# A change to a kernel

A Trainium2 kernel in raw Bass for eight cores. Each change is traced through the code before it is run; then its result is given, and at the end why.

## The inputs

From the reference program:

~~~python
kernel_name = 'mk_adj_seq_d4_adj_r2_3fea8d'
~~~

The reference program's inputs, by name, type and shape, before any split over the cores:

~~~text
x: float32 [8, 1024, 256]
adj: int32 [8, 1024, 1024]
L0_gnn_ln1_g: float32 [256]
L0_gnn_ln1_b: float32 [256]
L0_gnn_ln2_g: float32 [256]
L0_gnn_ln2_b: float32 [256]
L0_gnn_wq: float32 [256, 256]
L0_gnn_bq: float32 [256]
L0_gnn_wk: float32 [256, 256]
L0_gnn_bk: float32 [256]
L0_gnn_wv: float32 [256, 256]
L0_gnn_bv: float32 [256]
L0_gnn_wo: float32 [256, 256]
L0_gnn_bo: float32 [256]
L0_gnn_w1: float32 [256, 1024]
L0_gnn_b1: float32 [1024]
L0_gnn_w2: float32 [1024, 256]
L0_gnn_b2: float32 [256]
L1_gnn_W: float32 [512, 256]
L1_gnn_b: float32 [256]
L1_gnn_gamma: float32 [256]
L1_gnn_beta: float32 [256]
L2_gnn_Wq: float32 [256, 256]
L2_gnn_Wk: float32 [256, 256]
L2_gnn_Wv: float32 [256, 256]
L2_gnn_Wo: float32 [256, 256]
L2_gnn_bo: float32 [256]
L2_gnn_gamma: float32 [256]
L2_gnn_beta: float32 [256]
L3_gnn_Wq: float32 [2, 128, 256]
L3_gnn_bq: float32 [2, 128]
L3_gnn_Wk: float32 [2, 128, 256]
L3_gnn_bk: float32 [2, 128]
L3_gnn_Wc: float32 [2, 256, 256]
L3_gnn_ln_g: float32 [2, 256]
L3_gnn_ln_b: float32 [2, 256]
~~~

## The kernel

This version passes the check below. Parts that the changes do not touch are left out, as marked.

~~~python
import concourse.bass as bass
from concourse import mybir
from contextlib import ExitStack
F32 = mybir.dt.float32
F32R = mybir.dt.float32r
I32 = mybir.dt.int32
ALU = mybir.AluOpType
ACT = mybir.ActivationFunctionType
P = 128
D = 256
DC = D // P
BIG = 1.0e30
# ... lines 13 to 15 left out
class Preload:
    def __init__(self, nc, ctx, N, w1, w2, w_fold, w_dir, gamma, beta, b1, b2):
# ... lines 18 to 23 left out
        self.count = 16 * (3 + len(w_fold) + len(self.rows))
# ... lines 25 to 43 left out
class FirstNorm:
    def __init__(self, nc, ctx, x, z, tiles):
        def sb(name, shape):
            return ctx.enter_context(nc.sbuf_tensor(f"first_{name}", shape, F32))
# ... lines 48 to 71 left out
class AttentionWeights:
    def __init__(self, nc, ctx, tag, wq, wk, wv, wo, bq, bk, bo, gamma, beta, score_scale, preload=None):
        def sb(name, shape, dt=F32):
            return ctx.enter_context(nc.sbuf_tensor(f"{tag}_{name}", shape, dt))
# ... lines 76 to 103 left out
    def tensor(self, pe, banks):
        pe.wait_ge(self.preload.loaded, self.preload.count)
# ... lines 106 to 131 left out
def attention_layers(nc, consts, x_in, x_other, out, stored, mask, xT, weights, N):
    T = N // P
    HALF = 512
    L = len(weights)
    RING = 3
# ... lines 137 to 149 left out
    with nc.cleanup_on_exit(), ExitStack() as ctx:
        def sb(name, shape, dt=F32):
            return ctx.enter_context(nc.sbuf_tensor(f"att_{name}", shape, dt))
        def pb(name, shape):
            return ctx.enter_context(nc.psum_tensor(f"att_{name}", shape, F32))
        def sem(name):
            return nc.alloc_semaphore(name=f"att_{name}")
        ident, small = consts
# ... lines 158 to 175 left out
        ring = [ps_p[:], ps_t[:, 0:HALF], ps_t[:, HALF:2 * HALF]]
# ... lines 177 to 239 left out
        def _(act):
            def high(l, i):
                kind, n, w = order[l][i], base[l] + i, weights[l]
                act.wait_ge(proj_full, n + 1)
                ps = ring[n % RING]
# ... lines 245 to 285 left out
        def _(pe):
# ... lines 287 to 290 left out
            def fill(l, i):
                kind, n, w, j = order[l][i], base[l] + i, weights[l], order[l][i][1]
                ps = ring[n % RING]
                if n >= RING:
                    pe.wait_ge(proj_lo, n - RING + 1)
                if l > 0 and 0 < i < RING:
                    pe.wait_ge(exp_done, 2 * l * T)
                s = slice(j * HALF, (j + 1) * HALF)
                if kind[0] == "X":
# ... lines 300 to 303 left out
                    for c in range(DC):
                        for r in range(2):
                            mm = pe.transpose(ps[:, (2 * c + r) * P:(2 * c + r + 1) * P],
                                              xs[l % 2][:, 2 * j + r, c * P:(c + 1) * P], ident[:])
# ... lines 308 to 338 left out
            def turn(g):
# ... lines 340 to 342 left out
                for h in range(2):
                    if g > 0:
                        pe.wait_ge(exp_done, 2 * (g - 1) + h + 1)
                    for k in range(h * T // 2, (h + 1) * T // 2):
                        mm = pe.transpose(ps_t[:, k * P:(k + 1) * P], score[g % 2][:, k * P:(k + 1) * P], ident[:])
# ... lines 348 to 378 left out
        def _(dve):
# ... lines 380 to 383 left out
            def low(l, i):
                kind, n, w = order[l][i], base[l] + i, weights[l]
                dve.wait_ge(proj_hi, n + 1)
                ps = ring[n % RING]
# ... lines 388 to 481 left out
def direction_layer(nc, tag, consts, nextT, x_tok, x_new, adj, mask, adjT, w_parts, bias, gamma, beta, N):
# ... lines 483 to 485 left out
    RING = 4
    HALF = 512
    NEXT = TURNED_BEFORE // 2
    with nc.cleanup_on_exit(), ExitStack() as ctx:
        def sb(name, shape, dt=F32):
            return ctx.enter_context(nc.sbuf_tensor(f"{tag}_{name}", shape, dt))
        def pb(name, shape):
            return ctx.enter_context(nc.psum_tensor(f"{tag}_{name}", shape, F32))
# ... lines 494 to 497 left out
        ident, small = consts
# ... lines 499 to 508 left out
        ring = [pb(f"ring{i}", [P, HALF]) for i in range(RING)]
# ... lines 510 to 518 left out
        def parts_of(n):
            ps = ring[n % RING][:]
# ... lines 521 to 590 left out
        def _(pe):
# ... lines 592 to 595 left out
            def turn(n, src, i):
                for c in range(DC):
                    for j in range(2):
                        mm = pe.transpose(ring[n % RING][:, (2 * c + j) * P:(2 * c + j + 1) * P],
                                          src[:, 2 * i + j, c * P:(c + 1) * P], ident[:])
                mm.then_inc(proj_full, 1)
            def turn_next(i):
                pe.wait_ge(proj_lo, NP + i - RING + 1)
# ... lines 604 to 620 left out
            for n in range(NP):
                if n >= RING:
                    pe.wait_ge(proj_lo, n - RING + 1)
                if n < XB:
                    turn(n, x_tok, n)
                else:
                    pe.wait_ge(proj_lo, (n - XB) // 2 + 1)
                    s = slice((n - XB) * P, (n - XB + 1) * P)
                    for c in range(DC):
                        mm = three(ring[n % RING][:].rearrange("p (j n) -> p j n", j=2), xT_hi[:, c, s], xT_lo[:, c, s],
# ... lines 631 to 702 left out
class HeadsBias:
    def __init__(self, nc, ctx, tag, adj, N):
        def sb(name, shape, dt=F32):
            return ctx.enter_context(nc.sbuf_tensor(f"{tag}_{name}", shape, dt))
# ... lines 707 to 732 left out
def heads_project(nc, tag, consts, x_in, x_tok, qT, kT, q_stack, k_stack, qk_in, v, bias, g1, b1, wq, bq, wk, bk, wv, bv, N):
    T = N // P
    HALF = 512
    RING = 7
# ... lines 737 to 742 left out
    with nc.cleanup_on_exit(), ExitStack() as ctx:
        def sb(name, shape, dt=F32):
            return ctx.enter_context(nc.sbuf_tensor(f"{tag}_{name}", shape, dt))
# ... lines 746 to 758 left out
        ident, small = consts
# ... lines 760 to 762 left out
        ring = [ctx.enter_context(nc.psum_tensor(f"{tag}_ring{i}", [P, HALF], F32)) for i in range(RING)]
        ps_c = ctx.enter_context(nc.psum_tensor(f"{tag}_ps_c", [P, HALF], F32))
# ... lines 765 to 776 left out
        @block.sync
        def _(sp):
            for j in range(XQ):
                part = slice(j * T // XQ, (j + 1) * T // XQ)
                sp.dma_start(x_tok[:, part, :], x_t[:, part, :]).then_inc(x_loaded[j], 16)
            for i, w in ((1, wk), (0, wq), (2, wv)):
                sp.dma_start(w_raw[i][:], w.rearrange("(c p) n -> p c n", p=P)).then_inc(w_in[i], 16)
            sp.dma_start(bv_row[:], bv.partition_broadcast(P)).then_inc(bv_in, 16)
            for g in range(2):
                bias.load(sp, g)
            for c in range(DC):
                sp.wait_ge(low, AT["K", c, 1] + 1)
                stack_chunk(sp, k_stack, kT, K_PARTS, qk_in[c], c, slice(0, N))
                sp.wait_ge(low, max(AT["K", c, 1], AT["Q", c, 0]) + 1)
                stack_chunk(sp, q_stack, qT, Q_PARTS, qk_in[c], c, slice(0, EARLY_TILES * P))
        @block.gpsimd
        def _(pool):
            pool.memset(ident[:], 0.0).then_inc(ready, 1)
            for k, value in enumerate((-0.5, -1.0, EPS)):
                pool.memset(small[:, k:k + 1], value).then_inc(ready, 1)
            pool.wait_ge(ready, 4)
            pool.affine_select(out=ident[:], in_=ident[:], compare_op=ALU.not_equal, fill=1.0,
                               base=0, pattern=[[-1, P]], channel_multiplier=1).then_inc(ready, 1)
            for j in range(2):
                half = slice(j * HT, (j + 1) * HT)
                e = [small[:, k:k + 1].to_broadcast([P, HT]) for k in range(3)]
                pool.wait_ge(stats_done, (j + 1) * HT)
                pool.tensor_tensor(ln_c[:, 0, half], mean_var[:, half, 1], e[2], ALU.add).then_inc(rstd_part, 1)
                pool.wait_ge(rstd_part, 3 * j + 1)
                pool.tensor_tensor(ln_c[:, 1, half], ln_c[:, 0, half], e[0], ALU.pow).then_inc(rstd_part, 1)
                pool.wait_ge(rstd_part, 3 * j + 2)
                pool.tensor_tensor(ln_c[:, 3, half], mean_var[:, half, 0], ln_c[:, 1, half], ALU.mult).then_inc(rstd_part, 1)
                pool.wait_ge(rstd_part, 3 * j + 3)
                pool.tensor_tensor(ln_c[:, 2, half], ln_c[:, 3, half], e[1], ALU.mult).then_inc(rstd_done, 1)
            for g in range(2):
                bias.make_bias(pool, g)
        @block.scalar
        def _(act):
            for i, vector in enumerate((g1, b1, bq, bk)):
                act.dma_start(vec_rows[:, i, :], vector.rearrange("(c p) -> c p", p=P)).then_inc(vec_in, 16)
            def normalise(j):
                act.wait_ge(rstd_done, j + 1)
                for t in range(j * HT, (j + 1) * HT):
                    act.activation(z[:, t, :], x_tok[:, t, :], ACT.Identity, bias=ln_c[:, 2, t:t + 1],
                                   scale=ln_c[:, 1, t:t + 1]).then_inc(z_done, 1)
            normalise(0)
            for n, tile in enumerate(SEQ):
                if tile == ("K", 0, 0):
                    normalise(1)
                if tile[0] == "V":
                    continue
                act.wait_ge(full, n + 1)
                if tile[0] == "X":
                    ts = slice(2 * tile[1] * P, (2 * tile[1] + 2) * P)
                    act.activation(zT_hi[:, :, ts], ring[n % RING][:].rearrange("p (c n) -> p c n", c=DC), ACT.Identity).then_inc(high, 1)
                else:
                    kind, m, k = tile
                    if k == 0 and m == 0:
                        act.wait_ge(qk_bias_made, 1 if kind == "K" else 2)
                    s = slice(k * HALF, (k + 1) * HALF)
                    act.activation((qT, kT)[kind == "K"][0][:, m, s], ring[n % RING][:], ACT.Identity,
                                   bias=qk_bias[:, int(kind == "K"), m:m + 1]).then_inc(high, 1)
                if tile in (("Q", 1, 0), ("Q", 1, 1)):
                    for part in range(2):
                        bias.make_edges(act, tile[2], part)
        @block.tensor
        def _(pe):
            def three(out, l_hi, l_lo, r_hi, r_lo, n, last):
                pe.matmul(out, l_hi, r_hi, start=(n == 0), stop=False)
                pe.matmul(out, l_hi, r_lo, start=False, stop=False)
                return pe.matmul(out, l_lo, r_hi, start=False, stop=(n == last))
            def shift_columns(i):
                pe.wait_ge(col_made, 1)
                pe.wait_ge(w_in[i], 16)
                for m in range(DC):
                    for c in range(DC):
                        mm = pe.matmul(ps_c[:, 8 + i * DC + m:9 + i * DC + m],
                                       w_raw[i][:, c, m * P:(m + 1) * P], col[:, 1, c:c + 1], start=(c == 0), stop=(c == DC - 1))
                mm.then_inc(shift_qk, 1)
            def order_columns(i):
# ... lines 857 to 867 stand in the diff
                if n >= RING:
                    pe.wait_ge(low, n - RING + 1)
                if kind == "X":
                    pe.wait_ge(z_done, 2 * tile[1] + 2)
                    for c in range(DC):
                        for r in range(2):
                            mm = pe.transpose(ps[:, (2 * c + r) * P:(2 * c + r + 1) * P],
                                              z[:, 2 * tile[1] + r, c * P:(c + 1) * P], ident[:])
                elif kind == "V":
                    if tile[1] == 0:
                        pe.wait_ge(w_split, 3)
                        pe.wait_ge(wide_made, DC)
                        pe.wait_ge(qk_bias_made, 2)
                        for c in range(DC):
                            mm = pe.matmul(ps_c[:, D:2 * D], shift_wide[:, c, :], w_raw[2][:, c, :], start=(c == 0), stop=(c == DC - 1))
                        mm.then_inc(shift_v, 1)
                    for r in range(2):
                        t = 2 * tile[1] + r
                        ts = slice(t * P, (t + 1) * P)
                        for c in range(DC):
                            mm = three(ps[:, r * D:(r + 1) * D], zT_hi[:, c, ts], zT_lo[:, c, ts], w_hi[2][:, c, :],
                                       w_lo[2][:, c, :], c, DC - 1)
                else:
                    which, m, k = int(kind == "K"), tile[1], tile[2]
                    if m == 0 and k == 0:
                        if which == 1:
                            shift_columns(1)
                            order_columns(1)
                        pe.wait_ge(w_split, 2 - which)
                    pe.wait_ge(low, AT["X", 2 * k + 1] + 1)
                    ws, ts = slice(m * P, (m + 1) * P), slice(k * HALF, (k + 1) * HALF)
                    for c in range(DC):
                        mm = three(ps[:], w_hi[which][:, c, ws], w_lo[which][:, c, ws], zT_hi[:, c, ts], zT_lo[:, c, ts], c, DC - 1)
                mm.then_inc(full, 1)
                if tile == ("K", 0, 0):
                    pe.wait_ge(qk_bias_made, 1)
                    shift_columns(0)
                if tile == ("Q", 0, 0):
                    order_columns(0)
        @block.vector
        def _(dve):
            def statistics(j):
                tiles = range(j * HT, (j + 1) * HT)
                for t in tiles:
                    if t * XQ % T == 0:
                        dve.wait_ge(x_loaded[t * XQ // T], 16)
                    dve.bn_stats(stats[:, t, :], x_tok[:, t, :]).then_inc(stat_part, 1)
                dve.wait_ge(stat_part, (j + 1) * HT)
                for t in tiles:
                    dve.bn_aggr(mean_var[:, t, :], stats[:, t, :]).then_inc(stats_done, 1)
            def high_weights(i):
                dve.wait_ge(w_in[i], 16)
                for c in range(DC):
                    dve.tensor_scalar(w_gain[i][:, c, :], w_raw[i][:, c, :], q_gain[:, c:c + 1] if i == 0 else col[:, 0, c:c + 1],
                                      None, ALU.mult).then_inc(w_scaled, 1)
                dve.wait_ge(w_scaled, DC * (1, 0, 2)[i] + DC)
                dve.tensor_copy(by_head(w_hi[i], i), in_heads(w_gain[i])).then_inc(w_high, 1)
            def low_weights(i):
                dve.wait_ge(w_high, (1, 0, 2)[i] + 1)
                dve.tensor_tensor(by_head(w_lo[i], i), in_heads(w_gain[i]), by_head(w_hi[i], i).bitcast(F32), ALU.subtract).then_inc(w_split, 1)
            def sum_columns(i):
                dve.wait_ge(shift_qk, 2 - i)
                dve.tensor_tensor(qk_sum[:, i, :], ps_c[:, 8 + i * DC:8 + (i + 1) * DC], col[:, 2 + i, :], ALU.add).then_inc(sum_made, 1)
            def bias_columns(i):
                dve.wait_ge(ordered, 2 - i)
                dve.tensor_scalar(qk_bias[:, i, :], ps_c[:, 16 + i * DC:16 + (i + 1) * DC], (SCALE, 1.0)[i], None, ALU.mult).then_inc(qk_bias_made, 1)
            dve.wait_ge(ready, 5)
            dve.tensor_copy(by_dim[:].rearrange("p (d r) -> p r d", r=GROUP), ident[:].rearrange("p (r d) -> p r d", r=GROUP)).then_inc(by_dim_made, 1)
            statistics(0)
            dve.wait_ge(vec_turned, 1)
            dve.tensor_copy(col[:], ps_c[:, 0:4 * DC].rearrange("p (i c) -> p i c", i=4)).then_inc(col_made, 1)
            statistics(1)
            dve.wait_ge(col_made, 1)
            dve.tensor_scalar(q_gain[:], col[:, 0, :], SCALE, None, ALU.mult).then_inc(gain_made, 1)
            for c in range(DC):
                dve.tensor_copy(shift_wide[:, c, :], col[:, 1, c:c + 1].to_broadcast([P, P])).then_inc(wide_made, 1)
            dve.wait_ge(gain_made, 1)
            high_weights(1)
            low_weights(1)
            for n, tile in enumerate(SEQ):
# ... lines 948 to 959 left out
                if tile == ("V", 0):
                    dve.wait_ge(bv_in, 16)
                    dve.wait_ge(shift_v, 1)
                    dve.tensor_tensor(v_bias[:], ps_c[:, D:2 * D], bv_row[:], ALU.add).then_inc(v_bias_made, 1)
# ... lines 964 to 968 left out
                if tile[0] == "X":
                    ts = slice(2 * tile[1] * P, (2 * tile[1] + 2) * P)
                    dve.tensor_tensor(zT_lo[:, :, ts], ring[n % RING][:].rearrange("p (c n) -> p c n", c=DC),
                                      zT_hi[:, :, ts].bitcast(F32), ALU.subtract).then_inc(low, 1)
                elif tile[0] == "V":
                    k = tile[1]
                    dve.tensor_tensor(v[:, 2 * k:2 * k + 2, :, :], ring[n % RING][:].rearrange("p (t h d) -> p t h d", t=2, h=H),
                                      v_bias[:].rearrange("p (h d) -> p h d", h=H).unsqueeze(1).to_broadcast([P, 2, H, HD]),
                                      ALU.add).then_inc(low, 1)
                else:
# ... lines 979 to 983 left out
                    dve.scalar_tensor_tensor(lo[:, m, s], ring[n % RING][:], qk_bias[:, int(kind == "K"), m:m + 1],
# ... lines 985 to 987 left out
def heads_attend(nc, tag, consts, x_res, x_new, qT, kT, q_stack, k_stack, qk_in, v, bias, preload, first_norm, wo, bo, N):
    T = N // P
    HALF = 512
# ... lines 991 to 993 left out
    with nc.cleanup_on_exit(), ExitStack() as ctx:
        def sb(name, shape, dt=F32):
            return ctx.enter_context(nc.sbuf_tensor(f"{tag}_{name}", shape, dt))
        def pb(name, shape):
            return ctx.enter_context(nc.psum_tensor(f"{tag}_{name}", shape, F32))
# ... lines 999 to 1002 left out
        ident = consts[0]
# ... lines 1004 to 1089 left out
        def _(pe):
# ... lines 1091 to 1119 left out
            def turn(n):
                pe.wait_ge(exp_done, n + 1)
                for k in range(2):
                    wait_free("turn", n, k)
                    for c in range(T // 2):
                        at = k * HALF + c * P
                        mm = pe.transpose(bank("turn", n, k)[:, c * P:(c + 1) * P], prob[n % 2][:, at:at + P], ident[:])
# ... lines 1127 to 1148 left out
            def turn_raw(g):
                pe.wait_ge(raw_done, g + 1)
                wait_free("raw", g)
                for c in range(DC):
                    mm = pe.transpose(bank("raw", g)[:, c * P:(c + 1) * P], outT[:, c, :], ident[:])
                mm.then_inc(raw_turned, 1)
            def turn_att(g):
                pe.wait_ge(att_done, g + 1)
                wait_free("att", g)
                for c in range(DC):
                    mm = pe.transpose(bank("att", g)[:, c * P:(c + 1) * P],
                                      att[:].rearrange("p h d -> p (h d)")[:, c * P:(c + 1) * P], ident[:])
# ... lines 1161 to 1250 left out
def mlp_layer(nc, tag, consts, x_tok, x_out, preload, following, w_dir_parts, N):
    HALF = 512
    CT = HALF // P
    NC = N // HALF
    with nc.cleanup_on_exit(), ExitStack() as ctx:
        def sb(name, shape, dt=F32):
            return ctx.enter_context(nc.sbuf_tensor(f"{tag}_{name}", shape, dt))
        def pb(name, shape):
            return ctx.enter_context(nc.psum_tensor(f"{tag}_{name}", shape, F32))
        def sem(name):
            return nc.alloc_semaphore(name=f"{tag}_{name}")
        ident, small = consts
# ... lines 1263 to 1312 left out
        def _(act):
# ... lines 1314 to 1318 left out
            act.wait_ge(preload.loaded, preload.count)
# ... lines 1320 to 1336 left out
        def _(pe):
# ... lines 1338 to 1341 left out
            def turn(c):
# ... lines 1343 to 1345 left out
                for d in range(DC):
                    for t in range(CT):
                        mm = pe.transpose(ps_z[:, d, t * P:(t + 1) * P], src[:, t, d * P:(d + 1) * P], ident[:])
# ... lines 1349 to 1377 left out
        def _(dve):
# ... lines 1379 to 1396 left out
            dve.wait_ge(preload.loaded, preload.count)
# ... lines 1398 to 1423 left out
def graph_net(nc, x, adj, adj_turned, ln1_g, ln1_b, ln2_g, ln2_b, wq0, bq0, wk0, bk0, wv0, bv0, wo0, bo0, w1, b1, w2, b2,
# ... lines 1425 to 1430 left out
    with ExitStack() as tokens:
        x_a, x_b = (tokens.enter_context(nc.sbuf_tensor(f"x_{n}", [P, T, D], F32)) for n in "ab")
        consts = [tokens.enter_context(nc.sbuf_tensor(n, [P, w], F32)) for n, w in (("ident", P), ("small", 3))]
# ... lines 1434 to 1482 left out
~~~

## The check

Each version is built for the chip and then run in the instruction-level simulator with its race detector on. The run must end, and the outputs must be finite and agree with the reference within bounds. A version can fail by a data race, a semaphore race, a deadlock, NaN or inf, wrong values, a read of memory that it has not written, or a refusal by the build. The simulator fills memory that was never written with NaN and refuses most reads of bytes that still belong to an earlier tile.

## Change 1, to the kernel above

~~~diff
--- before.py
+++ after.py
@@ -857,11 +857,16 @@
                 pe.wait_ge(by_dim_made, 1)
                 pe.wait_ge(sum_made, 2 - i)
                 pe.matmul(ps_c[:, 16 + i * DC:16 + (i + 1) * DC], by_dim[:], qk_sum[:, i, :], start=True, stop=True).then_inc(ordered, 1)
+            def keep_busy(count):
+                for i in range(count):
+                    pe.transpose(ring[RING - 1][:, i % 4 * P:(i % 4 + 1) * P], ident[:], ident[:])
             pe.wait_ge(ready, 5)
+            keep_busy(18)
             pe.wait_ge(vec_in, 16 * 4)
             for i in range(4):
                 mm = pe.transpose(ps_c[:, i * DC:(i + 1) * DC], vec_rows[:, i, :], ident[0:DC, 0:DC])
             mm.then_inc(vec_turned, 1)
+            keep_busy(14)
             for n, tile in enumerate(SEQ):
                 kind = tile[0]
                 ps = ring[n % RING]
~~~

### Trace

1. The single hunk, in `heads_project`, on the TensorE queue:
   - It adds `keep_busy(count)`, which transposes `ident[:]` against `ident[:]` into `ring[RING - 1]`, columns `i % 4 * P` to `+P`.
   - It calls `keep_busy(18)` between `pe.wait_ge(ready, 5)` and `pe.wait_ge(vec_in, 16 * 4)`.
   - It calls `keep_busy(14)` after the `vec_turned` increment and before the `SEQ` loop.
   - It touches PSUM tensor `ring6`, SBUF `ident`, and no semaphore.

2. Shapes and bounds. `RING = 7`, so the target is `ring[6]`, `[P, 512]` F32. The index `i % 4` runs 0, 1, 2, 3, giving columns 0:128, 128:256, 256:384 and 384:512. For i = 17 the slice is 128:256; for i = 13 it is also 128:256. Each output is `[128, 128]` fp32, inside one 2 KiB bank. Operands `ident[:]` are `[128, 128]` F32 in SBUF, and other lines use `ident[:]` as the identity with an F32 source of 128 columns, so the form is the same. Input and identity being one tensor means two reads of the same bytes, which conflict with nothing.

3. Is `ident` complete when read? Pool increments `ready` once for the memset of `ident`, three times for the `small` memsets, then waits for 4, then `affine_select` increments to 5. `pe.wait_ge(ready, 5)` stands before `keep_busy(18)`. Value 5 needs all five, the `affine_select` included, so the read is ordered. No printed later line in this function writes `ident`; DVE's `by_dim` copy only reads it.

4. Does another engine touch `ring[6]` during the new writes? At n = 6, ACT passes `act.wait_ge(full, n + 1)`, that is `full >= 7`, unless the tile is "V". `full` rises only by `mm.then_inc(full, 1)` in the loop, after both `keep_busy` calls in PE program order. The Trainium skill's TensorE page states that matmuls start and complete in program order, so the seventh increment follows the completion of every added transpose. DVE's own wait lies in left-out lines 964 to 968; its data comes from the same tile, and those lines are unchanged.

5. Is PE's own write at n = 6 ordered after the added ones? Both are TensorE writes to one bank. The n = 6 write does not make the `low` wait under `n >= RING`, since that is false, and none is needed for an earlier reader, as there is none. PE to PE relies on queue order, and the PSUM page says PSUM writes land in issue order. Row tiles: K = 128 in each case, so both use the full array, not different row tiles. Repeated writes to 0:128 at i = 0, 4, 8 and so on follow the same rule.

6. Accumulation bits. An fp32 transpose leaves `has_written` set on those columns. What comes at n = 6? If it is a transpose, it overwrites as the other X tiles do on later trips. If it is a matmul tile, `three` issues `start=(n == 0)` with c = 0 first, which clears the bank's bits and overwrites. For V, r = 1 starts again in the same bank on its own columns after r = 0 has finished, and nothing later accumulates on r = 0. Leftover identity values cannot enter a sum.

7. Could `ring[6]` share a bank with `ps_c`? Seven rings of 512 fp32 at 2 KiB each, plus `ps_c` of 2 KiB, come to 8 × 2 KiB = 16 KiB, exactly the eight banks. So `ps_c`, which DVE reads after `vec_turned`, stands in a different bank from `ring6`; the second `keep_busy(14)` running beside DVE's `col` copy does not collide.

8. The previous owner of that physical bank: do earlier functions' readers still run? `nc.cleanup_on_exit()` closes each section, and `ps_c` and the other rings are written here without any further wait on an earlier layer. The new write comes after `ready` 5. Whether `heads_project` runs first is in left-out lines; ring writes at n = 0 to 5 lack such a wait as well, but they come after `z_done`, a later event. The order between sections is the job of the context's exit, and the `vec_rows` transposes into `ps_c` were already equally early.

9. Deadlock and counts. No added instruction waits or increments, so `vec_turned` is still reached once by the fourth `vec_rows` transpose, and `full` keeps its numbering. The loop variable `i` inside `keep_busy` is local. `mm` is not reassigned: `mm.then_inc(vec_turned, 1)` comes before the second call.

10. Forecast: the riskiest new access is the `ring[6]` write before tile 6. It is closed by `act.wait_ge(full, n + 1)`, by in-order PE completion and, for `ident`, by `pe.wait_ge(ready, 5)`. The result is never read. The version is expected to pass.

Verdict before the run: it passes the check (chance of passing: 92 in 100).

### Result

The version passed the check. It also gave the right result on a Trainium2 chip.

## Why change 1 passed

A near version failed with a data race:

~~~text
PsumBankConflict: PSUM bank conflict (core 0): DVE READ(proj_ps_c) and the earlier PE WRITE(proj_ps_c) both use PSUM bank 7, partitions 0-31, and nothing orders them: the earlier instruction is PE instruction #36 and engine DVE is only synchronized with PE instructions through #22.
Prior Instruction I-197 :  PE Matmult out=[dt.float32@proj_ps_c_set+384:[[512, 128], [1, 128]]] in=[dt.float32@ident_set:[[128, 128], [1, 128]], dt.float32@ident_set:[[128, 128], [1, 128]]] start_tensor_calc=True stop_tensor_calc=True is_transpose=True tile_size=(128, 128) tile_position=(0, 0) 
[cut]
~~~

From that version to this one:

~~~diff
--- before.py
+++ after.py
@@ -860,5 +860,5 @@
             def keep_busy(count):
                 for i in range(count):
-                    pe.transpose(ps_c[:, D + i % 2 * P:D + (i % 2 + 1) * P], ident[:], ident[:])
+                    pe.transpose(ring[RING - 1][:, i % 4 * P:(i % 4 + 1) * P], ident[:], ident[:])
             pe.wait_ge(ready, 5)
             keep_busy(18)
~~~

The easy place to break is the second call, `keep_busy(14)`. It follows `mm.then_inc(vec_turned, 1)`, which releases DVE to run `dve.tensor_copy(col[:], ps_c[:, 0:4 * DC]...)`. PE is then free to write while DVE reads `ps_c`.

The near version aimed those transposes at `ps_c[:, D + i % 2 * P:...]`. The message counts match: 18 + 4 = 22 PE instructions reach the `vec_turned` increment, and 22 + 14 = 36 is the last transpose. For i = 13 its column is 256 + 128 = 384, the `+384` printed. The message names only the tensor, but the DVE read is that `col` copy: DVE is synchronized only through #22, and every other printed DVE read of `ps_c` first waits for `shift_qk`, `ordered` or `shift_v`, which PE raises after #36. Columns 256 and up do not overlap the 8 read, but the PSUM page states the rule: two engines on the same bank × quadrant collide, whatever the address.

In this version `ring[RING - 1][:, i % 4 * P:...]` is a separate tensor; seven rings and `ps_c`, 2 KiB each, fill the eight banks. The next users of that bank come at tile 6. PE's own write there follows the added ones in order, and ACT, where it reads, waits for `full` 7. `ident` is complete at `pe.wait_ge(ready, 5)`. The chip result was also right.

The trace in hindsight. The forecast was right. Step 7 decided it: eight banks of 2 KiB, so "the second `keep_busy(14)` running beside DVE's `col` copy does not collide"; the near version's failure is that collision.

Step 8 has a false phrase: the `vec_rows` transposes "were already equally early". They follow `pe.wait_ge(vec_in, 16 * 4)`, while `keep_busy(18)` waits only for `ready` 5. Its claim that the writes at n = 0 to 5 "come after `z_done`" rests on `SEQ`, which is left out. Step 4 leaves DVE's wait to left-out lines. The pass settles for the simulator that no earlier section's reader and no DVE read of `ring[6]` conflicts in this kernel.

To carry over. When filler PE work is added around a semaphore increment, check which engine that increment releases and which PSUM bank it reads; disjoint columns of the same bank × quadrant are not enough.
